# A change to a kernel

A Trainium2 kernel in Tile for eight cores. Each change is traced through the code before it is run; then its result is given, and at the end why.

## The inputs

From the reference program:

~~~python
kernel_name = 'mk_hybrid_d1_jaxref_r8_21788d'
~~~

The reference program's inputs, by name, type and shape, before any split over the cores:

~~~text
L0_attn_a_x: bfloat16 [2, 1024, 256]
L0_attn_a_wq: bfloat16 [256, 256]
L0_attn_a_wk: bfloat16 [256, 64]
L0_attn_a_wv: bfloat16 [256, 64]
L0_attn_a_wo: bfloat16 [256, 256]
L0_attn_b_Wq: bfloat16 [256, 256]
L0_attn_b_bq: bfloat16 [256]
L0_attn_b_Wk: bfloat16 [256, 256]
L0_attn_b_bk: bfloat16 [256]
L0_attn_b_Wv: bfloat16 [256, 256]
L0_attn_b_bv: bfloat16 [256]
L0_attn_b_Wo: bfloat16 [256, 256]
L0_attn_b_bo: bfloat16 [256]
L0_ffn_w_gate_up: bfloat16 [2048, 256]
L0_ffn_w_down: bfloat16 [256, 1024]
~~~

## The kernel

This version passes the check below.

~~~python
from itertools import chain
import ml_dtypes
import numpy as np
import concourse.bass as bass
import concourse.tile as tile
from concourse import mybir
BF = mybir.dt.bfloat16
F32 = mybir.dt.float32
F16 = mybir.dt.float16
ACTF = mybir.ActivationFunctionType
ALU = mybir.AluOpType
AX = mybir.AxisListType
NEG = -1.0e30
PARTS = ((0, 128), (128, 256))
SPLIT = 4
BANKS = (((0, 1, 2, 3),), ((0, 1, 2, 3), (4, 5, 6, 7)))
def pieces(part, bank):
    lo, hi = PARTS[part]
    out, off = [], 0
    for j in BANKS[part][bank]:
        q0 = max(lo, 32 * j)
        out.append((j, off, q0 - lo, hi - q0))
        off += hi - q0
    return out, off
def _f16(a):
    return np.ascontiguousarray(a).astype(np.float16)
def _tables():
    freq = 10000.0 ** (-(np.arange(4) * (2.0 / 8)))
    row = np.arange(128) % 32
    d, quad = row // 4, row % 4
    sign = np.where(d % 2 == 0, -1.0, 1.0)
    def tab(pos, is_b):
        ph = pos[None, :] * freq[d // 2][:, None]
        return np.where(is_b[:, None], sign[:, None] * np.sin(ph), np.cos(ph))
    tk = tab(np.arange(1024).astype(np.float64), quad % 2 == 1)
    percore = np.zeros((4, 128, 256))
    mask = np.zeros((4, 128, 288))
    kap = np.arange(128)
    tau = np.arange(128) % 32
    kb = 4 * (kap % 32) + kap // 32
    for i in range(4):
        percore[i] = tab(4.0 * np.arange(256) + i, quad >= 2)
        mask[i, :, 0:128] = np.where(kap[None] <= 4 * tau[:, None] + i, 0, NEG)
        mask[i, :, 128:256] = np.where(kb[None] <= 4 * tau[:, None] + i, 0, NEG)
        mask[i, :, 256:288] = tau[:, None] == np.arange(32)[None]
    return _f16(tk), _f16(percore), mask.astype(ml_dtypes.bfloat16)
class Side:
    def __init__(self, gen):
        self.gen, self.over = gen, False
    def step(self):
        if not self.over:
            self.over = next(self.gen, self) is self
    def drain(self):
        while not self.over:
            self.step()
def input_shard_spec():
    return {"L0_attn_a_x": ("core_a", None, None)}
def kernel(tc, ins, outs):
    _Kernel(tc, ins, outs).run()
class _Kernel:
    def __init__(self, tc, ins, outs):
        self.tc, self.nc, self.ins, self.out = tc, tc.nc, ins, outs[0]
    def run(self):
        tc, nc = self.tc, self.nc
        with (
            tc.sbuf_pool(name="const", bufs=1) as cp,
            tc.sbuf_pool(name="work", bufs=2) as wp,
            tc.psum_pool(name="ps", bufs=1) as pp,
            tc.tile_pool(name="dram", bufs=1, space=bass.MemoryType.DRAM) as dp,
            nc.allow_non_contiguous_dma(reason="small bias loads"),
        ):
            self.cp, self.wp, self.pp, self.dp = cp, wp, pp, dp
            self.loads()
            self.acc = pp.tile([128, 2, 256], F32, name="acc", tag="acc", bufs=1)
            nc.vector.memset(self.acc[:], 0.0)
            self.nacc = 0
            self.pend = []
            self.done = 0
            with tc.manual_schedule(engines={mybir.EngineType.PE, mybir.EngineType.DVE, mybir.EngineType.Activation, mybir.EngineType.Pool}):
                self.body()
    def drive(self, main, side):
        for _ in main:
            side.step()
    def body(self):
        side = Side(chain(self.project_a(), self.early(8, self.take("OTa"), self.wox, self.take("x_own"), "a")))
        side.step()
        self.drive(self.attention_a(0), side)
        self.drive(self.attention_a(1), side)
        side.drain()
        self.side = None
        self.done = 0
        self.tail_a()
        self.drive(self.attention_b(0), self.side)
        self.drive(self.attention_b(1), self.side)
        self.side.drain()
        self.tail_b()
    def take(self, name):
        return lambda: getattr(self, name)
    def loads(self):
        nc, cp, ins = self.nc, self.cp, self.ins
        tk_np, pc_np, mk_np = _tables()
        mk_d = nc.inline_tensor(mk_np, "masks")
        tk_d = nc.inline_tensor(tk_np, "rope_k")
        pc_d = nc.inline_tensor(pc_np, "percore")
        id_d = nc.inline_tensor(_f16(np.eye(128)), "ident")
        idb_d = nc.inline_tensor(np.eye(128).astype(ml_dtypes.bfloat16), "identb")
        self.pid = nc.partition_id()
        self.i = i = self.pid % 4
        self.b = self.pid // 4
        x = ins["L0_attn_a_x"]
        self.x_all = cp.tile([128, 8, 256], BF, name="x_all")
        xv = x[0].rearrange("(j p) d -> p j d", p=128)
        self.w3 = cp.tile([128, 2, 384], BF, name="w3")
        self.xT = cp.tile([128, 2, 1024], BF, name="xT")
        self.tk = cp.tile([128, 1024], F16, name="tk")
        self.pc = cp.tile([128, 256], F16, name="pc")
        self.mk = cp.tile([128, 288], BF, name="mk")
        self.ident = cp.tile([128, 128], F16, name="ident")
        S = SPLIT
        nc.sync.dma_start(out=self.x_all[:, 0:S], in_=xv[:, 0:S])
        for k, (n, a, b) in enumerate((("wk", 256, 320), ("wq", 0, 256), ("wv", 320, 384))):
            nc.scalar.dma_start(out=self.w3[:, :, a:b], in_=ins["L0_attn_a_" + n].rearrange("(c p) n -> p c n", p=128))
        nc.sync.dma_start_transpose(out=self.xT[:, :, 0 : 128 * S], in_=x[0, 0 : 128 * S])
        self.identb = cp.tile([128, 128], BF, name="identb")
        nc.scalar.dma_start(out=self.identb[:], in_=idb_d[:])
        nc.scalar.dma_start(out=self.tk[:], in_=tk_d[:])
        nc.sync.dma_start(out=self.x_all[:, S:8], in_=xv[:, S:8])
        nc.sync.dma_start_transpose(out=self.xT[:, :, 128 * S :], in_=x[0, 128 * S :])
        nc.sync.dma_start(out=self.ident[:], in_=id_d[:])
        nc.gpsimd.dma_start(
            out=self.pc[:], in_=pc_d[bass.ds(i, 1)].rearrange("o p f -> (o p) f")
        )
        nc.gpsimd.dma_start(
            out=self.mk[:], in_=mk_d[bass.ds(i, 1)].rearrange("o p f -> (o p) f")
        )
        self.ones = cp.tile([128, 128], BF, name="ones")
        nc.vector.memset(self.ones[:], 1.0 / 256)
        self.eps = cp.tile([128, 1], F32, name="eps")
        nc.vector.memset(self.eps[:], 1e-5)
        self.half = cp.tile([128, 8], F32, name="half")
        nc.vector.memset(self.half[:], -0.5)
        self.vauga = cp.tile([128, 8, 8, 32], BF, name="vauga")
        nc.vector.memset(self.vauga[:, :, :, 8:32], 1.0)
        warm = self.pp.tile([128, 128], F32, name="warm", tag="s", bufs=3)
        for _ in range(60):
            nc.tensor.matmul(warm[:], self.ones[:], self.ones[:], start=True, stop=True)
        zero = self.zero = cp.tile([128, 1024], BF, name="zero")
        nc.gpsimd.memset(zero[:], 0.0)
        self.on = [cp.tile([128, 16, 32], F16, name=f"on{k}") for k in range(2)]
        self.bqk = cp.tile([128, 2, 4], BF, name="bqk")
        self.bvc = cp.tile([128, 4], BF, name="bvc")
        self.wox = cp.tile([128, 8, 256], BF, name="wox")
        for t in (self.wox, *self.on, self.bqk, self.bvc):
            nc.gpsimd.memset(t[:], 0.0)
        self.KTb = [cp.tile([128, 2, 512], F16, name=f"KTb{a}") for a in range(2)]
        self.hB = [cp.tile([128, 2, 512], F16, name=f"hB{a}") for a in range(2)]
        self.OTb = cp.tile([128, 4, 256], F16, name="OTb")
        self.vaugb = cp.tile([128, 8, 16, 32], BF, name="vaugb")
        self.rs = cp.tile([128, 8], F32, name="rsx")
        wo = ins["L0_attn_a_wo"].rearrange("(L g s d) n -> L g d s n", L=2, g=4, s=4)
        for L in range(2):
            for g in range(4):
                nc.sync.dma_start(out=self.wox[32 * g : 32 * g + 8, 4 * L : 4 * L + 4], in_=wo[L, g])
        self.wgu = cp.tile([128, 2, 2048], BF, name="wgu")
        nc.sync.dma_start_transpose(out=self.wgu[:], in_=ins["L0_ffn_w_gate_up"][:])
        self.wd = cp.tile([128, 8, 256], BF, name="wd")
        nc.sync.dma_start_transpose(out=self.wd[:], in_=ins["L0_ffn_w_down"][:])
        self.wkb, self.wvb = (cp.tile([128, 2, 256], BF, name=n) for n in ("wkb", "wvb"))
        nc.sync.dma_start_transpose(out=self.wkb[:], in_=ins["L0_attn_b_Wk"][:])
        nc.sync.dma_start_transpose(out=self.wvb[:], in_=ins["L0_attn_b_Wv"][:])
        self.wqb = cp.tile([128, 2, 512], BF, name="wqb")
        pad = self.dp.tile([512, 256], BF, name="padWq")
        nc.sync.dma_start(out=pad[:].rearrange("(p c) f -> p (c f)", p=128), in_=zero[:, 0:1024])
        for c in range(2):
            for p in range(2):
                nc.sync.dma_start(
                    out=pad[:].rearrange("(t g q d) n -> t g q (d n)", t=4, g=4, q=2)[2 * c + p, :, p],
                    in_=ins["L0_attn_b_Wq"].rearrange("(c g p d) n -> c g p (d n)", c=2, g=4, p=2)[c, :, p],
                )
        nc.sync.dma_start_transpose(out=self.wqb[:], in_=pad[:])
        pad = self.dp.tile([256, 512], BF, name="padWo")
        nc.sync.dma_start(out=pad[:].rearrange("(p c) f -> p (c f)", p=128), in_=zero[:, 0:1024])
        for c in range(2):
            for p in range(2):
                nc.sync.dma_start(
                    out=pad[:].rearrange("n (t g r) -> n t g r", t=4, g=4)[:, 2 * c + p, :, 0:16],
                    in_=ins["L0_attn_b_Wo"].rearrange("n (c g p d) -> n c g p d", c=2, g=4, p=2)[:, c, :, p],
                )
        self.wob = cp.tile([128, 4, 256], BF, name="wob")
        nc.sync.dma_start_transpose(out=self.wob[:], in_=pad[:])
        nc.sync.dma_start(out=self.bqk[:, 1, 0:2], in_=ins["L0_attn_b_bk"].rearrange("(c r) -> r c", c=2))
        bq, bv = (
            ins["L0_attn_b_" + n].rearrange("(c g p d) -> g p d c", c=2, g=4, p=2) for n in ("bq", "bv")
        )
        for g in range(4):
            for p in range(2):
                r = 32 * g + 16 * p
                nc.sync.dma_start(
                    out=self.bqk[r : r + 16, 0].rearrange("d (c p) -> d c p", p=2)[:, :, p], in_=bq[g, p]
                )
                nc.sync.dma_start(
                    out=self.bvc[32 * g : 32 * g + 16].rearrange("d (c p) -> d c p", p=2)[:, :, p], in_=bv[g, p]
                )
        self.bo = cp.tile([128, 256], BF, name="bo")
        nc.sync.dma_start(out=self.bo[:], in_=ins["L0_attn_b_bo"][:].partition_broadcast(128))
    def ybank(self, shape, name):
        return self.pp.tile(shape, F32, name=name, tag="y", bufs=1)
    def slot(self, shape, dt=F32, name="s"):
        return self.pp.tile(shape, dt, name=name, tag="s", bufs=3)
    def heat(self, n):
        ps = self.slot([128, 512], F32, "heat")
        for _ in range(n):
            self.nc.tensor.matmul(ps[:], self.zero[:, 0:128], self.zero[:, 0:512], start=True, stop=True)
    def ln(self, src, tag, act=False):
        nc, wp = self.nc, self.wp
        st = wp.tile([128, 6], F32, name="st" + tag, bufs=1)
        mv = wp.tile([128, 2], F32, name="mv" + tag, bufs=1)
        rs = wp.tile([128, 2], F32, name="rs" + tag, bufs=1)
        h = wp.tile([128, 256], F16, name="h" + tag, bufs=1)
        nc.vector.bn_stats(st[:], src)
        nc.vector.bn_aggr(mv[:], st[:])
        nc.gpsimd.tensor_scalar(rs[:, 0:1], mv[:, 1:2], 1e-5, None, ALU.add)
        nc.gpsimd.tensor_tensor(rs[:, 0:1], rs[:, 0:1], self.half[:, 0:1], ALU.pow)
        if act:
            nc.gpsimd.tensor_scalar(rs[:, 1:2], mv[:, 0:1], rs[:, 0:1], -1.0, ALU.mult, ALU.mult)
        yield
        if act:
            nc.scalar.activation(h[:], src, ACTF.Identity, bias=rs[:, 1:2], scale=rs[:, 0:1])
        else:
            nc.vector.tensor_scalar(h[:], src, mv[:, 0:1], rs[:, 0:1], ALU.subtract, ALU.mult)
        return h
    def turn(self, dst, h):
        nc = self.nc
        ps = self.slot([128, 2, 128], F16, "tp")
        for c in range(2):
            nc.tensor.transpose(ps[:, c], h[:, 128 * c : 128 * c + 128], self.ident[:])
        nc.scalar.copy(dst[:], ps[:])
    def attend(self, part, T, hd, kt, qt, vaug, kv_of, ot, mask, scale):
        banks = BANKS[part]
        for t in range(T):
            half = self.nacc % 2
            self.nacc += 1
            for b in range(len(banks)):
                p = self.scores(part, t, b, kt, qt, mask, scale)
                self.pend.append((part, t, b, p, half, hd, vaug, kv_of, ot, b == len(banks) - 1))
                if len(self.pend) > 2:
                    self.pv(*self.pend.pop(0))
                yield
    def warm(self, n):
        for k in range(n):
            for g in range(4):
                nc = self.nc
                nc.tensor.matmul(
                    self.acc[32 * g : 32 * g + 32, k % 2, 160:256],
                    self.zero[:, 0:32],
                    self.zero[:, 0:96],
                    start=False,
                    stop=False,
                    skip_group_check=True,
                )
    def flush(self):
        while self.pend:
            self.pv(*self.pend.pop(0))
    def scores(self, part, t, b, kt, qt, mask, scale):
        nc, wp = self.nc, self.wp
        lo, hi = PARTS[part]
        pcs, W = pieces(part, b)
        ps = [self.slot([128, 2, 512]) for _ in range(2)]
        for j, off, q0, w in pcs:
            diag = 32 * j >= lo
            for g in range(4) if diag else ():
                nc.tensor.matmul(
                    ps[g // 2][:, g % 2, off : off + 32],
                    mask[32 * g : 32 * g + 32],
                    self.mk[32 * g : 32 * g + 32, 256:288],
                    start=True,
                    stop=False,
                    skip_group_check=True,
                )
            for g in range(4):
                nc.tensor.matmul(
                    ps[g // 2][:, g % 2, off : off + w],
                    kt(g, t, j),
                    qt[32 * g : 32 * g + 32, t, q0:],
                    start=not diag,
                    stop=True,
                    skip_group_check=True,
                )
        out = []
        for pair in range(2):
            p = wp.tile([128, 2, W], BF, name="p", tag=f"p{W}", bufs=8)
            nc.scalar.activation(p[:], ps[pair][:, :, 0:W], ACTF.Exp, scale=scale)
            out.append(p)
        return out
    def pv(self, part, t, b, p, half, hd, vaug, kv_of, ot, last):
        nc, wp = self.nc, self.wp
        lo, hi = PARTS[part]
        nq = hi - lo
        acc = self.acc[:, half]
        jl = hi // 32 - 1
        pcs, W = pieces(part, b)
        for j, off, q0, w in pcs:
            for g in range(4):
                nc.tensor.matmul(
                    acc[32 * g : 32 * g + 32, q0:nq],
                    vaug[:, j, kv_of(g, t)],
                    p[g // 2][:, g % 2, off : off + w],
                    start=(j == 0),
                    stop=(j == jl),
                    skip_group_check=True,
                )
        self.warm(1)
        if not last or t % 2 == 0:
            return
        nb = nq // 32
        tr = wp.tile([128, 2 * nb, 32], F32, name="tr", tag=f"tr{part}")
        for k in range(2):
            nc.vector.transpose(
                tr[:, nb * k : nb * k + nb].rearrange("p a b -> p (a b)"), self.acc[:, k, 0:nq]
            )
        rl = wp.tile([128, 2 * nb, 1], F32, name="rl", tag=f"rl{part}")
        nc.vector.reciprocal(rl[:], tr[:, :, hd : hd + 1])
        on = self.on[t // 2 % 2]
        nc.vector.tensor_tensor(
            on[:, 0 : 2 * nb, 0:hd], tr[:, :, 0:hd], rl[:].to_broadcast([128, 2 * nb, hd]), ALU.mult
        )
        for k in range(2):
            nc.vector.transpose(
                ot[:, t - 1 + k, lo:hi], on[:, nb * k : nb * k + nb].rearrange("p a b -> p (a b)")
            )
        self.done += 2
    def out_proj(self, a, ts):
        T, ot, w, _, _ = self.stage
        for t in ts:
            self.nc.tensor.matmul(
                self.yo[:, a],
                ot[:, t, 128 * a : 128 * a + 128],
                w[:, t],
                start=(t == 0),
                stop=(t == T - 1),
                skip_group_check=True,
            )
    def early(self, T, ot, w, x0, tag):
        nc, cp = self.nc, self.cp
        while self.done < T:
            yield
        yield
        ot, x0 = ot(), x0()
        self.stage = T, ot, w, x0, tag
        self.yo = self.ybank([128, 2, 256], "yo")
        x1 = self.x1 = cp.tile([128, 2, 256], F32, name="x1" + tag)
        for t in range(0, T, 2):
            self.out_proj(0, (t, t + 1))
            yield
        nc.vector.tensor_tensor(x1[:, 0], self.yo[:, 0], x0[:, 0], ALU.add)
        yield
        h = yield from self.ln(x1[:, 0], tag + "0")
        yield
        hT = self.hT = [cp.tile([128, 2, 128], F16, name=f"hT{tag}{a}") for a in range(2)]
        self.turn(hT[0], h)
        yield
        for t in range(0, T - 2, 2):
            while self.done < min(T + t + 4, 2 * T - 2):
                yield
            self.out_proj(1, (t, t + 1))
            yield
    def finish(self, g):
        try:
            next(g)
        except StopIteration as e:
            return e.value
    def late(self, dst, then):
        nc, wp, cp = self.nc, self.wp, self.cp
        T, ot, w, x0, tag = self.stage
        x1 = self.x1
        hT = self.hT
        hm = [wp.tile([128, 8, 128], BF, name=f"hm{tag}{a}", bufs=1) for a in range(2)]
        gu, th = {}, {}
        def gate_up(a, st):
            ps = gu[a, st] = self.slot([128, 2, 512], F32, "gu")
            for m in range(4):
                for k in range(2):
                    o = 1024 * k + 128 * (4 * st + m)
                    for c in range(2):
                        nc.tensor.matmul(
                            ps[:, k, 128 * m : 128 * m + 128],
                            self.wgu[:, c, o : o + 128],
                            hT[a][:, c],
                            start=(c == 0),
                            stop=(c == 1),
                        )
            t = th[a, st] = wp.tile([128, 512], F32, name="th", tag="th", bufs=3)
            nc.scalar.activation(t[:], ps[:, 0], ACTF.Tanh, scale=0.5)
        def stt(a, st, dt=F32):
            sg = wp.tile([128, 512], dt, name="sg", tag="sg" + str(dt))
            nc.vector.scalar_tensor_tensor(sg[:], th[a, st][:], 1.0, gu[a, st][:, 0], ALU.add, ALU.mult)
            return sg
        def mult(a, st, sg, eng=None, up=None):
            o = hm[a][:, 4 * st : 4 * st + 4].rearrange("p m q -> p (m q)")
            (eng or nc.vector).tensor_tensor(o, sg[:], gu[a, st][:, 1] if up is None else up[:], ALU.mult)
        def down(a, st):
            for m in range(4 * st, 4 * st + 4):
                nc.tensor.matmul(
                    y[:, a], hm[a][:, m], self.wd[:, m], start=(m == 0), stop=(m == 7), skip_group_check=True
                )
        def residual(a):
            nc.vector.scalar_tensor_tensor(dst[:, a], y[:, a], 0.5, x1[:, a], ALU.mult, ALU.add)
        self.pv(*self.pend.pop(0))
        gate_up(0, 0)
        self.pv(*self.pend.pop(0))
        gate_up(0, 1)
        up = wp.tile([128, 512], BF, name="up", bufs=1)
        nc.scalar.copy(up[:], gu[0, 1][:, 1])
        sg = stt(0, 0)
        self.out_proj(1, (T - 2, T - 1))
        self.heat(3)
        nc.vector.tensor_tensor(x1[:, 1], self.yo[:, 1], x0[:, 1], ALU.add)
        g = self.ln(x1[:, 1], tag + "1")
        next(g)
        mult(0, 0, sg)
        h = self.finish(g)
        self.heat(4)
        y = self.ybank([128, 2, 256], "y")
        self.turn(hT[1], h)
        down(0, 0)
        sg = stt(0, 1, BF)
        mult(0, 1, sg, nc.gpsimd, up)
        gate_up(1, 0)
        down(0, 1)
        gate_up(1, 1)
        residual(0)
        g = then(0)
        next(g)
        mult(1, 0, stt(1, 0))
        down(1, 0)
        next(g)
        mult(1, 1, stt(1, 1))
        down(1, 1)
        residual(1)
        for _ in chain(g, then(1)):
            pass
    def project_a(self):
        nc, cp, wp = self.nc, self.cp, self.wp
        x = self.ins["L0_attn_a_x"]
        cm = self.slot([128, 384])
        for c in range(2):
            nc.tensor.matmul(cm[:], self.ones[:], self.w3[:, c], start=(c == 0), stop=(c == 1))
        wck = cp.tile([128, 2, 128], F16, name="wck")
        wcq = cp.tile([128, 2, 256], F16, name="wcq")
        def stats(a, b):
            mv = wp.tile([128, b - a, 2], F32, name="mvx", tag=f"mvx{a}", bufs=1)
            st = wp.tile([128, b - a, 6], F32, name="stx", tag=f"stx{a}", bufs=1)
            for j in range(a, b + 1):
                if j < b:
                    nc.vector.bn_stats(st[:, j - a], self.x_all[:, j])
                if j > a:
                    nc.vector.bn_aggr(mv[:, j - a - 1], st[:, j - a - 1])
            return mv
        rs = self.rs
        tkr = cp.tile([128, 1024], F16, name="tkr")
        pcr = cp.tile([128, 256], F16, name="pcr")
        xTo = cp.tile([128, 2, 256], BF, name="xTo")
        def spread(a, b):
            rh = wp.tile([128, 2, b - a], BF, name="rh", tag=f"rh{a}", bufs=1)
            nc.vector.tensor_copy(rh[:, 0], rs[:, a:b])
            nc.vector.tensor_tensor(rh[:, 1], rs[:, a:b], rh[:, 0], ALU.subtract)
            bc = self.slot([128, 8, 128]) if a == 0 else self.ybank([128, 4, 128], "bc")
            for j in range(b - a):
                for h in range(2):
                    nc.tensor.matmul(
                        bc[:, j],
                        rh[:, h, j : j + 1].to_broadcast([128, 128]),
                        self.identb[:],
                        start=(h == 0),
                        stop=(h == 1),
                    )
            return bc[:, 0 : b - a].rearrange("p j f -> p (j f)")
        def tables(a, b, bcf):
            nc.vector.tensor_tensor(tkr[:, 128 * a : 128 * b], self.tk[:, 128 * a : 128 * b], bcf, ALU.mult)
            nc.vector.tensor_tensor(
                pcr[:, 32 * a : 32 * b], self.pc[:, 32 * a : 32 * b], self.owned(bcf), ALU.mult
            )
        mv0 = stats(0, SPLIT)
        nc.scalar.activation(rs[:, 0:SPLIT], mv0[:, :, 1], ACTF.Sqrt, bias=self.eps[:])
        nc.vector.reciprocal(rs[:, 0:SPLIT], rs[:, 0:SPLIT])
        bcf = spread(0, SPLIT)
        nc.vector.tensor_tensor(
            wck[:], self.w3[:, :, 256:], cm[:, 256:].unsqueeze(1).to_broadcast([128, 2, 128]), ALU.subtract
        )
        nc.vector.tensor_tensor(
            wcq[:], self.w3[:, :, 0:256], cm[:, 0:256].unsqueeze(1).to_broadcast([128, 2, 256]), ALU.subtract
        )
        tables(0, SPLIT, bcf)
        wkx = cp.tile([128, 2, 2, 4, 8, 4], F16, name="wkx")
        for c in range(2):
            o = wkx[:, c].rearrange("p L g d (r q) -> p (L g d) r q", r=2)
            w = wck[:, c, 0:64]
            nc.scalar.copy(o[:, :, :, 0], w.unsqueeze(2).to_broadcast([128, 64, 2]))
            oe = wkx[:, c].rearrange("p L g (e f) (r q) -> p (L g e) f r q", f=2, r=2)
            we = w.rearrange("p (e f) -> p e f", f=2)
            for f in range(2):
                nc.scalar.copy(oe[:, :, f, :, 1], we[:, :, 1 - f : 2 - f].to_broadcast([128, 32, 2]))
        wqx = cp.tile([128, 2, 2, 4, 4, 8, 4], F16, name="wqx")
        for s in range(4):
            o = wqx[:, :, :, s].rearrange("p c L g d q -> p (c L) g d q")
            w = wcq[:].rearrange("p c (L g s d) -> p (c L) g s d", L=2, g=4, s=4)[:, :, :, s]
            nc.gpsimd.tensor_copy(o[:, :, :, :, 0:2], w.unsqueeze(4).to_broadcast([128, 4, 4, 8, 2]))
            we = w.rearrange("p k g (e f) -> p k g e f", f=2)
            oe = o.rearrange("p k g (e f) q -> p k g e f q", f=2)
            for f in range(2):
                nc.gpsimd.tensor_copy(
                    oe[:, :, :, :, f, 2:4], we[:, :, :, :, 1 - f : 2 - f].to_broadcast([128, 4, 4, 4, 2])
                )
        n0 = PARTS[0][1]
        for c in range(2):
            nc.scalar.copy(xTo[:, c, 0:n0], self.owned(self.xT[:, c, 0 : 4 * n0]))
        KT = self.KTa = cp.tile([128, 2, 1024], F16, name="KTa")
        QT = self.QTa = cp.tile([128, 8, 256], F16, name="QTa")
        self.OTa = cp.tile([128, 8, 256], F16, name="OTa")
        def key(L, a, b, ps, c):
            nc.tensor.matmul(
                ps, wkx[:, c, L].rearrange("p g d q -> p (g d q)"), self.xT[:, c, a:b], start=(c == 0), stop=(c == 1)
            )
        def keyout(L, a, b, ps):
            nc.vector.tensor_tensor(KT[:, L, a:b], ps, tkr[:, a:b], ALU.mult)
        def query(t0, n, part, ps):
            lo, hi = PARTS[part]
            for k in range(n):
                L, s = divmod(t0 + k, 4)
                for c in range(2):
                    nc.tensor.matmul(
                        ps[:, (hi - lo) * k : (hi - lo) * (k + 1)],
                        wqx[:, c, L, s].rearrange("p g d q -> p (g d q)"),
                        xTo[:, c, lo:hi],
                        start=(c == 0),
                        stop=(c == 1),
                    )
        def queryout(t0, n, part, ps):
            lo, hi = PARTS[part]
            nc.vector.tensor_tensor(
                QT[:, t0 : t0 + n, lo:hi],
                ps.rearrange("p (n q) -> p n q", n=n),
                pcr[:, lo:hi].unsqueeze(1).to_broadcast([128, n, hi - lo]),
                ALU.mult,
            )
        def values(a, b):
            vps = self.ybank([128, 8, 64], "vps")
            for j in range(a, b):
                for c in range(2):
                    nc.tensor.matmul(
                        vps[:, j - a],
                        self.xT[:, c, 128 * j : 128 * j + 128],
                        wck[:, c, 64:128],
                        start=(c == 0),
                        stop=(c == 1),
                    )
            return vps
        def valuesout(a, b, vps):
            nc.vector.tensor_tensor(
                self.vauga[:, a:b, :, 0:8],
                vps[:, 0 : b - a].rearrange("p j (k d) -> p j k d", d=8),
                rs[:, a:b].unsqueeze(2).unsqueeze(3).to_broadcast([128, b - a, 8, 8]),
                ALU.mult,
            )
        t = self.x_own = cp.tile([128, 2, 256], BF, name="x_own")
        xo = x.rearrange("o (t r) d -> (o r) t d", r=4)
        for a in range(2):
            nc.gpsimd.dma_start(
                out=t[:, a],
                in_=xo[bass.ds(self.i, 1), 128 * a : 128 * a + 128].rearrange("o t d -> (o t) d"),
            )
        def y(n):
            ps = self.ybank([128, 512], "pps")
            return ps, ps[:, 0:n]
        nc.gpsimd.memset(self.vaugb[:, :, :, 16:32], 1.0)
        def y(n):
            ps = self.ybank([128, 512], "pps")
            return ps, ps[:, 0:n]
        def k_piece(L, a, ps):
            for c in range(2):
                key(L, 512 * a, 512 * a + 512, ps, c)
            keyout(L, 512 * a, 512 * a + 512, ps)
        def q_piece(t0, part):
            _, ps = y(512)
            query(t0, 4, part, ps)
            queryout(t0, 4, part, ps)
        k_piece(0, 0, self.slot([128, 512], F32, "kps")[:])
        ps = self.slot([128, 512], F32, "qps")
        query(0, 4, 0, ps[:])
        queryout(0, 2, 0, ps[:, 0:256])
        yield
        queryout(2, 2, 0, ps[:, 256:512])
        valuesout(0, SPLIT, values(0, SPLIT))
        yield
        k_piece(1, 0, y(512)[1])
        mv1 = stats(SPLIT, 8)
        for c in range(2):
            nc.gpsimd.tensor_copy(xTo[:, c, n0:], self.owned(self.xT[:, c, 4 * n0 :]))
        nc.gpsimd.tensor_scalar(rs[:, SPLIT:], mv1[:, :, 1], 1e-5, None, ALU.add)
        nc.gpsimd.tensor_tensor(rs[:, SPLIT:], rs[:, SPLIT:], self.half[:, SPLIT:], ALU.pow)
        yield
        yield
        q_piece(4, 0)
        yield
        yield
        bcf = spread(SPLIT, 8)
        tables(SPLIT, 8, bcf)
        yield
        q_piece(0, 1)
        yield
        k_piece(0, 1, y(512)[1])
        yield
        yield
        valuesout(SPLIT, 8, values(SPLIT, 8))
        yield
        k_piece(1, 1, y(512)[1])
        yield
        q_piece(4, 1)
        yield
    def owned(self, ap):
        return ap.rearrange("p (t r) -> p t r", r=4)[:, :, bass.ds(self.i, 1)].rearrange("p t o -> p (t o)")
    def attention_a(self, part):
        KT = self.KTa
        return self.attend(
            part, 8, 8,
            lambda g, t, j: KT[32 * g : 32 * g + 32, t // 4, 128 * j : 128 * j + 128],
            self.QTa[:, :, 128 * part : 128 * part + 128], self.vauga, lambda g, t: 4 * (t // 4) + g, self.OTa,
            self.mk[:, 0:128], 8 ** -0.5,
        )
    def tail_a(self):
        nc, cp, wp = self.nc, self.cp, self.wp
        x2 = self.x2 = cp.tile([128, 2, 256], F32, name="x2")
        hT3 = [cp.tile([128, 2, 128], F16, name=f"hT3{a}") for a in range(2)]
        self.hG = [cp.tile([128, 8, 256], F16, name=f"hG{a}") for a in range(2)]
        self.QTb = [cp.tile([128, 4, 128], F16, name=f"QTb{a}") for a in range(2)]
        def queries(a):
            ps = self.slot([128, 4, 128], F32, "qb")
            for t in range(4):
                for k in range(2):
                    nc.tensor.matmul(
                        ps[:, t],
                        self.wqb[:, k, 128 * t : 128 * t + 128],
                        hT3[a][:, k],
                        start=(k == 0),
                        stop=(k == 1),
                    )
            return ps
        def queries_out(a, ps):
            nc.vector.tensor_tensor(
                self.QTb[a][:], ps[:], self.bqk[:, 0].unsqueeze(2).to_broadcast([128, 4, 128]), ALU.add
            )
        def send(a, h):
            self.turn(hT3[a], h)
            self.bcast(self.hG[a], hT3[a][:].rearrange("p c f -> p (c f)"), f"h{a}")
        def then(a):
            g = self.ln(x2[:, a], f"x{a}", act=(a == 0))
            next(g)
            if a == 0:
                yield
                send(a, self.finish(g))
                yield
                self.qps = queries(a)
                return
            queries_out(0, self.qps)
            h = self.finish(g)
            self.heat(3)
            self.start_b()
            send(a, h)
            queries_out(a, queries(a))
            self.start_b()
        self.late(x2, then)
    def start_b(self):
        if self.side is None:
            self.side = Side(chain(self.project_b(), self.early(4, self.take("OTb"), self.wob, self.take("x2b"), "b")))
        self.side.step()
    def project_b(self):
        nc, cp, wp = self.nc, self.cp, self.wp
        KT, hB = self.KTb, self.hB
        def gather(a):
            src = self.hG[a][:, bass.ds(self.b * 4, 4)].rearrange("p r (c j f) -> p r c j f", c=2, f=32)
            for c in range(2):
                nc.vector.tensor_copy(
                    hB[a][:, c].rearrange("p (j r f) -> p j r f", r=4, f=32), src[:, :, c].rearrange("p r j f -> p j r f")
                )
        def key(c, a, ps):
            for k in range(2):
                nc.tensor.matmul(
                    ps, self.wkb[:, k, 128 * c : 128 * c + 128], hB[a][:, k], start=(k == 0), stop=(k == 1)
                )
        def keyout(c, a, ps):
            o, bias = KT[a][:, c], self.bqk[:, 1, c : c + 1]
            if c + a == 0:
                nc.scalar.activation(o, ps, ACTF.Identity, bias=bias)
            else:
                nc.vector.tensor_scalar(o, ps, bias, None, ALU.add)
        def values(j0, ps):
            for j in range(2):
                b = 128 * (j0 % 4 + j)
                for c in range(2):
                    nc.tensor.matmul(
                        ps[:, j], hB[j0 // 4][:, c, b : b + 128], self.wvb[:, c], start=(c == 0), stop=(c == 1)
                    )
            nc.vector.tensor_copy(
                self.vaugb[:, j0 : j0 + 2, :, 0:16], ps[:].rearrange("p k (h d) -> p k h d", d=16)
            )
        def y():
            return self.ybank([128, 2, 256], "yb")
        gather(0)
        ps = self.slot([128, 2, 512], F32, "kb")
        for c in range(2):
            key(c, 0, ps[:, c])
        yield
        for c in range(2):
            keyout(c, 0, ps[:, c])
        values(0, y())
        yield
        values(2, self.slot([128, 2, 256], F32, "vb"))
        yield
        yield
        gather(1)
        for c in range(2):
            yield
            ps = self.ybank([128, 512], "kb")
            key(c, 1, ps[:])
            keyout(c, 1, ps[:])
        yield
        values(4, y())
        yield
        values(6, y())
        yield
        ps = self.ybank([128, 256], "bvo")
        for t in range(4):
            nc.tensor.matmul(
                ps[:], self.bvc[:, t : t + 1].to_broadcast([128, 128]), self.wob[:, t], start=(t == 0), stop=(t == 3)
            )
        bvo = wp.tile([128, 256], F32, name="bvo", bufs=1)
        nc.vector.tensor_tensor(bvo[:], ps[:], self.bo[:], ALU.add)
        self.x2b = cp.tile([128, 2, 256], F32, name="x2b")
        nc.gpsimd.tensor_tensor(
            self.x2b[:], self.x2[:], bvo[:].unsqueeze(1).to_broadcast([128, 2, 256]), ALU.add
        )
    def bcast(self, every, mine, stream):
        n = mine.shape[0]
        with self.tc.collective(
            replica_groups=[list(range(8))], shared_outs=[every[:]], sems=1, stream=stream
        ) as cc:
            (recv,) = cc.sems
            cc.remote_dma_broadcast_einops(every[:], mine, remote_sem=recv, repeat="R p f -> S p R f")
            cc.wait_inc(recv, 16, acquire=[every[:]])
    def attention_b(self, part):
        KT = self.KTb
        return self.attend(
            part, 4, 16,
            lambda g, t, j: KT[j // 4][32 * g : 32 * g + 32, t // 2, 128 * (j % 4) : 128 * (j % 4) + 128],
            self.QTb[part], self.vaugb, lambda g, t: 8 * (t // 2) + 2 * g + t % 2, self.OTb,
            self.mk[:, 128:256], 0.25,
        )
    def tail_b(self):
        nc, cp = self.nc, self.cp
        xo = cp.tile([128, 2, 256], BF, name="xo")
        ov = self.out.rearrange("b (a p i) d -> b a p i d", a=2, i=4)
        def then(a):
            G = cp.tile([128, 8, 256], BF, name=f"G{a}")
            if a == 0:
                yield
            self.bcast(G, xo[:, a], f"o{a}")
            if a == 0:
                yield
            Gv = G[:].rearrange("p (b i) d -> p b i d", b=2)
            for b in range(2):
                (nc.sync, nc.scalar)[b * a].dma_start(out=ov[b, a], in_=Gv[:, b])
        self.late(xo, then)
~~~

## The check

Each version is built for the chip and then run in the instruction-level simulator with its race detector on. The run must end, and the outputs must be finite and agree with the reference within bounds. A version can fail by a data race, a semaphore race, a deadlock, NaN or inf, wrong values, a read of memory that it has not written, or a refusal by the build. The simulator fills memory that was never written with NaN and refuses most reads of bytes that still belong to an earlier tile. Tile gives a tile its slot at its first write; tiles of one tag take their slots in the order in which the code first writes them, while other ready work may be reordered; a deadlock over slots is found when the kernel is built.

## Change 1, to the kernel above

~~~diff
--- before.py
+++ after.py
@@ -88,7 +88,6 @@
         self.drive(self.attention_a(1), side)
         side.drain()
         self.side = None
-        self.done = 0
         self.tail_a()
         self.drive(self.attention_b(0), self.side)
         self.drive(self.attention_b(1), self.side)
@@ -405,14 +404,14 @@
                 )
         def residual(a):
             nc.vector.scalar_tensor_tensor(dst[:, a], y[:, a], 0.5, x1[:, a], ALU.mult, ALU.add)
-        self.pv(*self.pend.pop(0))
         gate_up(0, 0)
         self.pv(*self.pend.pop(0))
+        self.pv(*self.pend.pop(0))
         gate_up(0, 1)
+        self.out_proj(1, (T - 2, T - 1))
         up = wp.tile([128, 512], BF, name="up", bufs=1)
         nc.scalar.copy(up[:], gu[0, 1][:, 1])
         sg = stt(0, 0)
-        self.out_proj(1, (T - 2, T - 1))
         self.heat(3)
         nc.vector.tensor_tensor(x1[:, 1], self.yo[:, 1], x0[:, 1], ALU.add)
         g = self.ln(x1[:, 1], tag + "1")
@@ -460,10 +459,12 @@
         tkr = cp.tile([128, 1024], F16, name="tkr")
         pcr = cp.tile([128, 256], F16, name="pcr")
         xTo = cp.tile([128, 2, 256], BF, name="xTo")
-        def spread(a, b):
+        def halves(a, b):
             rh = wp.tile([128, 2, b - a], BF, name="rh", tag=f"rh{a}", bufs=1)
             nc.vector.tensor_copy(rh[:, 0], rs[:, a:b])
             nc.vector.tensor_tensor(rh[:, 1], rs[:, a:b], rh[:, 0], ALU.subtract)
+            return rh
+        def spread(a, b, rh):
             bc = self.slot([128, 8, 128]) if a == 0 else self.ybank([128, 4, 128], "bc")
             for j in range(b - a):
                 for h in range(2):
@@ -483,7 +484,7 @@
         mv0 = stats(0, SPLIT)
         nc.scalar.activation(rs[:, 0:SPLIT], mv0[:, :, 1], ACTF.Sqrt, bias=self.eps[:])
         nc.vector.reciprocal(rs[:, 0:SPLIT], rs[:, 0:SPLIT])
-        bcf = spread(0, SPLIT)
+        bcf = spread(0, SPLIT, halves(0, SPLIT))
         nc.vector.tensor_tensor(
             wck[:], self.w3[:, :, 256:], cm[:, 256:].unsqueeze(1).to_broadcast([128, 2, 128]), ALU.subtract
         )
@@ -585,31 +586,41 @@
             query(t0, 4, part, ps)
             queryout(t0, 4, part, ps)
         k_piece(0, 0, self.slot([128, 512], F32, "kps")[:])
-        ps = self.slot([128, 512], F32, "qps")
-        query(0, 4, 0, ps[:])
-        queryout(0, 2, 0, ps[:, 0:256])
-        yield
-        queryout(2, 2, 0, ps[:, 256:512])
-        valuesout(0, SPLIT, values(0, SPLIT))
+        ps = self.slot([128, 128], F32, "qps")[:]
+        query(0, 1, 0, ps)
+        queryout(0, 1, 0, ps)
+        yield
+        vps = values(0, SPLIT)
+        ps = vps.rearrange("p j f -> p (j f)")[:, 256:384]
+        query(1, 1, 0, ps)
+        queryout(1, 1, 0, ps)
+        valuesout(0, SPLIT, vps)
+        yield
+        ps = y(256)[1]
+        query(2, 2, 0, ps)
+        queryout(2, 2, 0, ps)
+        for c in range(2):
+            nc.gpsimd.tensor_copy(xTo[:, c, n0:], self.owned(self.xT[:, c, 4 * n0 :]))
+        mv = [stats(j, j + 1) for j in (4,)]
         yield
         k_piece(1, 0, y(512)[1])
-        mv1 = stats(SPLIT, 8)
-        for c in range(2):
-            nc.gpsimd.tensor_copy(xTo[:, c, n0:], self.owned(self.xT[:, c, 4 * n0 :]))
-        nc.gpsimd.tensor_scalar(rs[:, SPLIT:], mv1[:, :, 1], 1e-5, None, ALU.add)
+        mv += [stats(j, j + 1) for j in (5,)]
+        yield
+        q_piece(4, 0)
+        yield
+        mv += [stats(j, j + 1) for j in (6, 7)]
+        for j in range(4):
+            nc.gpsimd.tensor_scalar(rs[:, SPLIT + j : SPLIT + j + 1], mv[j][:, :, 1], 1e-5, None, ALU.add)
         nc.gpsimd.tensor_tensor(rs[:, SPLIT:], rs[:, SPLIT:], self.half[:, SPLIT:], ALU.pow)
         yield
-        yield
-        q_piece(4, 0)
-        yield
-        yield
-        bcf = spread(SPLIT, 8)
+        rh = halves(SPLIT, 8)
+        yield
+        bcf = spread(SPLIT, 8, rh)
         tables(SPLIT, 8, bcf)
         yield
         q_piece(0, 1)
         yield
         k_piece(0, 1, y(512)[1])
-        yield
         yield
         valuesout(SPLIT, 8, values(SPLIT, 8))
         yield
@@ -663,14 +674,16 @@
                 return
             queries_out(0, self.qps)
             h = self.finish(g)
-            self.heat(3)
+            self.heat(9)
             self.start_b()
             send(a, h)
-            queries_out(a, queries(a))
+            self.more_queries = lambda: queries_out(a, queries(a))
+            self.start_b()
             self.start_b()
         self.late(x2, then)
     def start_b(self):
         if self.side is None:
+            self.done = 0
             self.side = Side(chain(self.project_b(), self.early(4, self.take("OTb"), self.wob, self.take("x2b"), "b")))
         self.side.step()
     def project_b(self):
@@ -706,10 +719,10 @@
         def y():
             return self.ybank([128, 2, 256], "yb")
         gather(0)
+        yield
         ps = self.slot([128, 2, 512], F32, "kb")
         for c in range(2):
             key(c, 0, ps[:, c])
-        yield
         for c in range(2):
             keyout(c, 0, ps[:, c])
         values(0, y())
@@ -718,6 +731,7 @@
         yield
         yield
         gather(1)
+        self.more_queries()
         for c in range(2):
             yield
             ps = self.ybank([128, 512], "kb")
~~~

### Trace

1. Hunks in diff order.
- `body`: `self.done = 0` leaves the line before `tail_a` (moved to `start_b`).
- `late`: order becomes `gate_up(0, 0)`, `pv`, `pv`, `gate_up(0, 1)`, `out_proj(1, ...)`, `up` copy. Touches acc, tag "s", tag "y" (yo).
- `spread` splits into `halves` (tile `rh`) and `spread(a, b, rh)`.
- `project_a`: the query for part 0 is cut into t=0, t=1, t=2..3; t=1 goes into columns 256:384 of the `vps` bank; `stats` runs per tile j=4..7 (tags mvx4..7, stx4..7); yields move.
- `then`: `heat(9)`, `more_queries` lambda, a third `start_b`; `start_b` zeroes `done`.
- `project_b`: a yield moves to just after `gather(0)`; `self.more_queries()` follows `gather(1)`.

2. `done` for layer a. Is it read between the old and new reset? `early` of a has ended, since `side.drain()` comes first. At that drain, `done` must reach `min(..., 2*T-2)` = 14: part 0 gives 8; of part 1 the two pending entries are (t=7, b=0) and (t=7, b=1), so t=1,3,5 give 6. 14 is reached, so that generator loop ends.

3. `done` for layer b. Now the reset happens at the first `start_b`, inside `then(1)`, after both tail pvs (which add 2). So b counts from 0. In b, part 0 gives 4; part 1 leaves (3,0),(3,1) pending, so t=1 gives 2: 6 in all. `early` needs `done < 4` false, then `min(8, 6)` = 6. Both are met, the second before the final drain. The count is now exact where it earlier carried a surplus 2; no endless generator.

4. `late` order. Does `out_proj(1, (6, 7))` read OTa before its write? The second pop is (t=7, b=1), whose two `nc.vector.transpose` calls write `ot[:, 6..7, 128:256]`. `out_proj` follows in program order; Tile inserts the wait. PE holds there for DVE; those DVE operations depend on acc, `on`, `tr` and `rl`, none of which waits for later PE work. The `y` tile (tag "y", one slot) is still made after the last yo read into `x1[:, 1]`. Slots of "s": gu00, gu01, heat fill three, as before; the last score tiles were already read by Exp operations issued before the tail. No slot cycle.

5. acc bits: with pv b=0 and b=1 now adjacent, the `start=(j == 0)` matmul and the accumulating ones keep their order; `gate_up` writes other banks. `warm` touches columns 160:256, outside nq=128. Unharmed.

6. `project_a` steps, numbered S1.. with one taken before attention.
- S1: KT L=0 keys 0:512, QT t=0. S2: values 0..3, QT t=1. S3: QT t=2,3, xTo upper half. S4: KT L=1 0:512. S5: QT 4..7. S6: rs 4:8. S7: `halves`. S8: `spread`, tables. S9: `q_piece(0,1)`. S10: `k_piece(0,1)`. S11: values 4..7. S12: `k_piece(1,1)`. S13: `q_piece(4,1)`.
- Scores of part 0 at t run after S(t+1). t=0 needs S1; t=1 needs S2; t=2 has S3; t=3 has S4, needing only S3; t=4 has S5, needing S4 and S5; t=7 has S8. All hold.
- First pv (t=0) is popped when t=2 is appended, after S3; vauga 0..3 came in S2.
- Part 1: t=0 b=0 after S9 needs upper QT 0..3: S9. t=0 b=1 after S10 needs KT L=0 512:1024: S10. Its pv is popped at t=1 b=1, after S12; vauga 4..7 came in S11. t=4 is long after S13.

7. Does the t=1 query damage the values in the shared bank? `vps` is [128, 8, 64] fp32, 2048 bytes, one bank; values fill columns 0:256, the query 256:384. The query's `start=(c == 0)` clears written-bits over the whole bank and all four quadrants, yet the Trainium skill's PSUM page says only bits are cleared, data stay. All values groups have finished by then and nothing adds to them again. The query's own c=1 matmul finds its bits set by c=0. Both DVE reads, `queryout` then `valuesout`, come after, and Tile serializes PE against DVE in a bank. Widths: `ps` 128, n=1, `pcr[:, 0:128]`; agree. `vps.rearrange` is called on the tile rather than on `vps[:]`; the documented usage shows a tensor taking `rearrange` directly, so this is a small remaining doubt.

8. S3: `y(256)[1]` is 256 wide, query writes 0:128 and 128:256, `queryout(2, 2, ...)` splits n=2. Tag "y" has one slot; vps is read fully before. Each later "y" tile of `project_a` is likewise read within its own step.

9. Stats: `stats(4, 5)` loops j=4,5: `bn_stats` at j=4, `bn_aggr` into `mv[:, 0]` at j=5. Four entries result; `mv[j][:, :, 1]` is [128, 1], matching `rs[:, 4+j:5+j]`. The four GpSimd adds read SBUF only and fill rs 4:8 before `pow`. `halves(4, 8)` then reads rs, two steps before any values scaling. rh4 has its own tag and one use. New order leaves `rs` written before every read.

10. `project_b` steps: N1 gather(0); N2 keys, keyout, values 0; N3 values 2; N4 empty; N5 gather(1), more_queries; N6, N7 KTb[1]; N8 values 4; N9 values 6; N10 bvo, x2b, then `early`. `then(1)` takes N1, N2, N3. Part 0 t=0 needs KTb[0] and QTb[0]: N2 and `queries_out(0, ...)` precede. pv t=0 at t=2 needs vaugb 0..3: N2, N3. Part 0 t=1, 2, 3 follow N4, N5, N6, so part 1 t=0 b=0 follows N7; QTb[1] came at N5. b=1 follows N8; KTb[1] is complete. Its pv comes at t=1 b=1 after N10, with vaugb 4..7 from N8, N9.

11. Does `more_queries` exist at N5, and is `a` right? It is assigned after N1 and before N2; the closure keeps `a` = 1 of that generator. `hT3[1]` comes from a bufs=1 pool under its own name and was written by `send(1, h)`. The "qb" slot is read by DVE right after; DVE's `gather(1)` before it waits for h1 from all cores, but every core issued its h1 broadcast in the tail, ahead of this wait. No cross-core cycle.

12. N2's `y()` takes tag "y" after `residual(1)`, the last read of late's `y`; `then(1)` runs after that. "kb" and "vb" take "s" slots whose earlier holders (qps, heat, tp) are read by earlier instructions. `heat(9)` only repeats matmuls on one tile.

13. `early` for b: at N10 `done` is 4 (p0 t=3 popped at part 1 t=0 b=1); `out_proj(0, (0, 1))` at N11 reads OTb 0:128, written. `out_proj(1, (0, 1))` waits for 6, set by part 1 t=1. Sound.

14. Weighing: no read precedes its write, no slot or cross-core cycle appears, counts terminate. The riskiest new access is the query into the values bank; finished values groups, followed by `valuesout(0, SPLIT, vps)`, close it. The forecast is a pass, with slight doubt over `vps.rearrange`.

Verdict before the run: it passes the check (chance of passing: 88 in 100).

### Result

The version passed the check.

## Why change 1 passed

A near version read memory that it had not written, or went out of bounds:

~~~text
concourse.bass_interp.WorkerFailure: Worker process crashed during simulation: 1 (exit code 1), 2 (exit code 1), 3 (exit code 1), 4 (exit code 1), 5 (exit code 1), 6 (exit code 1), 7 (exit code 1), 8 (exit code 1)
Worker 1 raised RuntimeError: Attempt to read data for sbuf tensor QTa_334 (id: 49) accessed memory that's uninitialized
(The other workers' errors are in this exception's `raised`, and on stderr.)
~~~

From that version to this one:

~~~diff
--- before.py
+++ after.py
@@ -614,5 +614,4 @@
         nc.gpsimd.tensor_tensor(rs[:, SPLIT:], rs[:, SPLIT:], self.half[:, SPLIT:], ALU.pow)
         yield
-        yield
         rh = halves(SPLIT, 8)
         yield
~~~

The tightest place is the count of generator steps in `project_a` against `drive`. One `side.step()` precedes attention, and part 0 of `attention_a` yields 8 times, so S2 to S9 have run when part 1 scores t=0, b=0. Those scores read `QTa` columns 128:256 through `qt[32 * g : 32 * g + 32, t, q0:]`, and only `q_piece(0, 1)` writes them for t=0. In this version it is S9: exactly in time, no step spare. Before the change it was S8.

The near version had one more `yield` after the `pow` line. That moves `halves` to S8, `spread` to S9 and `q_piece(0, 1)` to S10, so the matmul of part 1, t=0 is traced before its operand's write. Tile tracks a dependency on an earlier traced write, so nothing holds that read back. The message agrees: `QTa_334` "accessed memory that's uninitialized"; it names the tensor, and the pair of lines follows from the count. `k_piece(0, 1)` would slip to S11 as well, after the t=0, b=1 scores that need it by S10.

The deciding rule comes from the code: program order of writer and reader, set by counting yields.

On a chip. No chip run of this version is shown, and a pass in the simulator leaves that open.

The trace in hindsight. Step 6 decided it: "t=0 b=0 after S9 needs upper QT 0..3: S9" is the very margin that the near version loses. Step 9 is false in "two steps before any values scaling": `halves` is S7 and `valuesout(SPLIT, 8, ...)` is S11, four steps; nothing rested on it. Step 12 is false in counting `heat` among the holders that are read: no instruction reads the `heat` tile, so its slot waits only for its own matmuls, and the conclusion stands. Step 14 calls the query in the values bank the riskiest access, while the near run shows the spare-less `q_piece(0, 1)` to be the nearer fault. The doubt in steps 7 and 14 over `vps.rearrange` is settled: the build accepted it and the run agreed with the reference. No step rested on left-out lines.

To carry over. When yields are moved in a generator interleaved with another, number its steps and compare, for each piece, the step that writes it with the step after which its first reader is traced; look first where they are equal.
